# A change to a kernel

A Trainium2 kernel in raw Bass. Each change is traced through the code before it is run; then its result is given, and at the end why.

## The inputs

From the reference program:

~~~python
kernel_name = 'mk_sandwich_d2_jaxref_r8_f052e8'
~~~

The reference program's inputs, by name, type and shape:

~~~text
L0_attn_x: float32 [1, 2048, 256]
L0_attn_q_w: float32 [256, 256]
L0_attn_k_w: float32 [256, 256]
L0_attn_v_w: float32 [256, 256]
L0_attn_q_b: float32 [256]
L0_attn_k_b: float32 [256]
L0_attn_v_b: float32 [256]
L0_attn_out_w: float32 [256, 256]
L0_attn_out_b: float32 [256]
L0_ffn_gate_w: float32 [16, 256]
L0_ffn_w_gate_up: float32 [16, 256, 352]
L0_ffn_w_down: float32 [16, 176, 256]
L0_ffn_shared_gate_up: float32 [256, 704]
L0_ffn_shared_down: float32 [352, 256]
L1_attn_w_qkv: float32 [256, 8192]
L1_attn_w_z: float32 [256, 4096]
L1_attn_w_b: float32 [256, 32]
L1_attn_w_a: float32 [256, 32]
L1_attn_conv_w: float32 [4, 8192]
L1_attn_dt_bias: float32 [32]
L1_attn_A_log: float32 [32]
L1_attn_norm_w: float32 [128]
L1_attn_w_out: float32 [4096, 256]
L1_ffn_gate_w: int32 [1024, 256]
L1_ffn_gate_scale: float32 [1024]
L1_ffn_up_w: int32 [1024, 256]
L1_ffn_up_scale: float32 [1024]
L1_ffn_down_w: int32 [256, 1024]
L1_ffn_down_scale: float32 [256]
~~~

## The kernel

This version passes the check below. Parts that the changes do not touch are left out, as marked.

~~~python
from contextlib import ExitStack
import concourse.bass as bass
from concourse import mybir
F32 = mybir.dt.float32
BF16 = mybir.dt.bfloat16
U32 = mybir.dt.uint32
I32 = mybir.dt.int32
ALU = mybir.AluOpType
ACT = mybir.ActivationFunctionType
AX = mybir.AxisListType
ds = bass.ds
P = 128
T = 2048
D = 256
NT = T // P
KD = D // P
LN_EPS = 1e-5
HEADS, DH = 16, 16
# ... lines 19 to 25 left out
ROUTED_TILES = (T * 2 - EXPERTS) // P + EXPERTS
# ... lines 27 to 31 left out
def flat(ap):
    names = "abcde"[: len(ap.shape) - 1]
    return ap.rearrange(f"p {' '.join(names)} -> p ({' '.join(names)})")
class Core:
    def __init__(self, nc, ctx):
        self.nc, self.ctx, self.n = nc, ctx, 0
# ... lines 38 to 41 left out
        self.identb = self.sb(ctx, "identb", [P, P], BF16)
        self.ones = self.sb(ctx, "ones_row", [1, P], F32)
        self.norm = {n: self.sem(ctx, "norm_" + n) for n in (
            "stats_done", "var_done", "rstd_done", "scaled", "added", "turned", "copied", "stored")}
        self.counted = dict.fromkeys(self.norm, 0)
    def sb(self, ctx, name, shape, dt):
        return ctx.enter_context(self.nc.sbuf_tensor(name, shape, dt))
    def ps(self, ctx, name, shape, dt=F32):
        return ctx.enter_context(self.nc.psum_tensor(name, shape, dt))
    def sem(self, ctx, name):
        return ctx.enter_context(self.nc.semaphore(name))
def setup(c, x_dram):
    nc = c.nc
    with ExitStack() as ctx:
        x_in = c.sem(ctx, "x_in")
        ident0 = c.sem(ctx, "ident_zeroed")
        ident1 = c.sem(ctx, "ident_made")
# ... lines 59 to 64 left out
        def _(pool):
# ... lines 66 to 68 left out
            pool.affine_select(out=c.ident[:, :], in_=c.ident[:, :], compare_op=ALU.not_equal, fill=1.0,
                               base=0, pattern=[[-1, P]], channel_multiplier=1).then_inc(ident1, 1)
            pool.wait_ge(ident1, 1)
            pool.tensor_copy(c.identb[:, :], c.ident[:, :])
def norm_phase(c, tag, add_branch, want_t=True, out_dram=None, normed=None):
    nc = c.nc
    rounds = (1 if add_branch else 0) + (1 if want_t else 0)
    with ExitStack() as ctx:
# ... lines 77 to 82 left out
        stats_done, var_done, rstd_done, scaled, added, turned, copied, stored = c.norm.values()
# ... lines 84 to 90 left out
        def _(dve):
            def normalise(src, r):
# ... lines 93 to 100 left out
                with dve.Fori(0, NT) as t:
                    dve.tensor_scalar(normed[:, ds(t, 1), :].rearrange("p a s -> p (a s)"),
                                      src[:, ds(t, 1), :].rearrange("p a s -> p (a s)"),
                                      mv[:, ds(t, 1), 0:1].rearrange("p a s -> p (a s)"), rstd[:, ds(t, 1)],
                                      ALU.subtract, ALU.mult).then_inc(scaled, 1)
# ... lines 106 to 131 left out
def transpose_tiles(c, block, src, dst, tp, ready, ready_base, turned, copied, was=0):
    @block.tensor
    def _(pe):
        for i in range(NT // 2):
# ... lines 136 to 143 left out
            last.then_inc(turned, 1)
    @block.scalar
    def _(act):
        for i in range(NT // 2):
            act.wait_ge(turned, was + i + 1)
            out = dst[:, :, 2 * i * P:(2 * i + 2) * P].rearrange("p k (j c) -> p j k c", j=2)
            act.activation(out, tp[i % 2][:, :, :, :], ACT.Copy).then_inc(copied, 1)
def qkv_phase(c, QT, KT, V, w_dram, bias_dram, rope_dram):
    nc = c.nc
    with ExitStack() as ctx:
        W = flat(c.Y[:, 0:6, :]).rearrange("p (k n) -> p k n", k=KD)
        bias = c.sb(ctx, "qkv_bias", [1, 3 * D], F32)
# ... lines 156 to 167 left out
        loaded = c.sem(ctx, "qkv_loaded")
        xs_free = c.sem(ctx, "xs_free")
        xs_ready = c.sem(ctx, "xs_ready")
        qkv_free = c.sem(ctx, "qkv_free")
        qkv_done = c.sem(ctx, "qkv_done")
        rope_step = c.sem(ctx, "rope_step")
        hi_done = c.sem(ctx, "hi_done")
        rest_done = c.sem(ctx, "rest_done")
        mid_done = c.sem(ctx, "mid_done")
        lo_done = c.sem(ctx, "lo_done")
        q_stacked = c.sem(ctx, "q_stacked")
        k_stacked = c.sem(ctx, "k_stacked")
        tp_done = c.sem(ctx, "stack_tp_done")
        tp_copied = c.sem(ctx, "stack_tp_copied")
        block = ctx.enter_context(nc.Block())
        @block.sync
        def _(sp):
            sp.dma_start(W, w_dram).then_inc(loaded, 16)
            sp.dma_start(bias[:, :], bias_dram).then_inc(loaded, 16)
# ... lines 187 to 195 left out
        def _(pe):
# ... lines 197 to 199 left out
            with pe.Fori(0, NT // 2) as i:
                for j in range(2):
# ... lines 202 to 209 left out
                    for s, stacked in ((0, q_stacked), (1, k_stacked)):
                        pe.wait_ge(stacked, t + 1)
                        for half in range(2):
                            pe.wait_ge(tp_copied, 4 * t + 2 * s + half + 1)
# ... lines 214 to 219 left out
        def _(act):
            act.sem_inc(tp_copied, 4)
            with act.Fori(0, NT // 2) as i:
                for j in range(2):
                    t = 2 * i + j
                    act.wait_ge(qkv_done, t + 1)
                    act.activation(V[:, ds(t, 1), :, :].rearrange("p a h d -> p (a h d)"), v_ps[j][:, 0:D],
                                   ACT.Copy).then_inc(xs_free, 1)
                    act.wait_ge(rest_done, 2 * t + 1)
                    act.activation(flat(hi), flat(rest), ACT.Copy).then_inc(hi_done, 1)
                    act.wait_ge(rest_done, 2 * t + 2)
                    act.activation(flat(mid), flat(rest), ACT.Copy).then_inc(mid_done, 1)
# ... lines 232 to 236 left out
                    for s, dst in ((0, QT), (1, KT)):
                        for half in range(2):
                            act.wait_ge(tp_done, 4 * t + 2 * s + half + 1 + 4)
                            act.activation(dst[0:SPLIT_ROWS, 8 * half:8 * half + 8, ds(t * P, P)],
                                           tp[2 * s + half][0:SPLIT_ROWS, :, :], ACT.Copy).then_inc(tp_copied, 1)
        @block.vector
        def _(dve):
            dve.sem_inc(qkv_free, 2)
            half = DH // 2
            dve.memset(KT[SPLIT_ROWS:SCORE_ROWS, :, :], 1.0)
            dve.wait_ge(loaded, 48)
            with dve.Fori(0, NT // 2) as i:
                for j in range(2):
# ... lines 250 to 256 left out
                    dve.tensor_tensor(rot[:, :, half:DH], src[:, :, 0:half], table(1, half, half),
                                      ALU.mult).then_inc(qkv_free, 1)
# ... lines 259 to 261 left out
                    dve.tensor_tensor(rest, rest, hi, ALU.subtract).then_inc(rest_done, 1)
                    dve.wait_ge(mid_done, t + 1)
                    dve.tensor_tensor(lo[:, :, :], rest, mid, ALU.subtract).then_inc(lo_done, 1)
# ... lines 265 to 270 left out
def attention_phase(c, QT, KT, V):
# ... lines 272 to 277 left out
    with ExitStack() as ctx:
# ... lines 279 to 290 left out
        s = {n: c.sem(ctx, n) for n in (
            "pad_set", "v_staged_sem", "ring_filled", "ring_read", "sc_done", "exp_done", "pv_done", "max_step",
# ... lines 293 to 321 left out
        def _(pe):
# ... lines 323 to 336 left out
            def scores(e, u):
# ... lines 338 to 340 left out
                if e:
                    pe.wait_ge(s["exp_done"], 2 * (e - 1) + u + 1)
# ... lines 343 to 346 left out
            def weigh(e):
                h, kt = divmod(e, NT)
                pe.wait_ge(s["exp_done"], 2 * e + 2)
# ... lines 350 to 393 left out
        def _(act):
            for t in range(LAST):
                e = t - LAG
                if 0 <= e < STEPS:
                    for u in range(2):
# ... lines 399 to 401 left out
                        act.activation(probs[:, e % 2, u * 2 * BQ:(u + 1) * 2 * BQ], flat(sc[u][:, :, :]),
                                       ACT.Exp, scale=float(DH) ** -0.5).then_inc(s["exp_done"], 1)
                if e >= NT and e % NT == 0:
# ... lines 405 to 407 left out
                    act.activation(out_sb[:, :], o_ps[:, :], ACT.Copy).then_inc(s["o_copied"], 1)
# ... lines 409 to 416 left out
        def _(sp):
            for h in range(HEADS):
                sp.wait_ge(s["max_copied"], h + 1)
                for part in range(MAX_ROWS):
                    row = SPLIT_ROWS + part
                    dst = QT[row:row + 1, h:h + 1, :].rearrange("r a (t c) -> r (a t) c", t=NT)
                    sp.dma_start(dst, max_t[part * NT:(part + 1) * NT, :]).then_inc(s["rows_in"], 16)
        @block.vector
        def _(dve):
            dve.memset(max_parts[:, MAX_ROWS:, :], 0.0)
            links = 2 * MAX_ROWS - 1
            def split_maxima(i):
# ... lines 429 to 432 left out
                if i:
                    dve.wait_ge(s["ring_filled"], number["rows", i - 1, 0] + 1)
                for part in range(MAX_ROWS - 1):
                    dve.tensor_copy(max_parts[:, part, :], neg_max[:, :]).then_inc(s["max_step"], 1)
                    dve.wait_ge(s["max_step"], links * i + 2 * part + 2)
                    dve.tensor_tensor(neg_max[:, :], neg_max[:, :], max_parts[:, part, :], ALU.subtract
                                      ).then_inc(s["max_step"], 1)
                    dve.wait_ge(s["max_step"], links * i + 2 * part + 3)
# ... lines 441 to 465 left out
def projection_phase(c, w_dram, bias_dram):
    nc = c.nc
    with ExitStack() as ctx:
        W = c.sb(ctx, "out_w", [P, KD, D], F32)
        bias = c.sb(ctx, "out_bias", [1, D], F32)
        ps = [c.ps(ctx, f"proj_ps{i}", [P, 512]) for i in range(2)]
        loaded = c.sem(ctx, "out_w_loaded")
        done = c.sem(ctx, "proj_done")
        copied = c.sem(ctx, "proj_copied")
        block = ctx.enter_context(nc.Block())
        @block.sync
        def _(sp):
            sp.dma_start(W[:, :, :], w_dram).then_inc(loaded, 16)
            sp.dma_start(bias[:, :], bias_dram).then_inc(loaded, 16)
        @block.tensor
        def _(pe):
            pe.wait_ge(loaded, 32)
            for t in range(NT):
# ... lines 484 to 488 left out
                pe.matmul(ps[t % 2][:, 0:D], c.ones[:, :], bias[:, :], start=False, stop=True).then_inc(done, 1)
        @block.scalar
        def _(act):
            for t in range(NT):
                act.wait_ge(done, t + 1)
                act.activation(c.Y[:, t, :], ps[t % 2][:, 0:D], ACT.Copy).then_inc(copied, 1)
def turn_phase(c, tag):
    with ExitStack() as ctx:
        tp = [c.ps(ctx, f"{tag}_tp{i}", [P, 2, KD, P]) for i in range(2)]
        turned = c.sem(ctx, f"{tag}_turned")
        copied = c.sem(ctx, f"{tag}_copied")
        block = ctx.enter_context(c.nc.Block())
        transpose_tiles(c, block, c.Y, c.XT, tp, None, 0, turned, copied)
def moe_phase(c, normed, a):
# ... lines 503 to 509 left out
    with ExitStack() as ctx:
# ... lines 511 to 516 left out
        before = f("before", [P, P])
# ... lines 518 to 551 left out
        s = {n: c.sem(ctx, "moe_" + n) for n in names}
        x_in = [c.sem(ctx, f"moe_x_in{i}") for i in range(AHEAD)]
        y_out = [c.sem(ctx, f"moe_y_out{i}") for i in range(4)]
        gathered = [c.sem(ctx, f"moe_gathered{i}") for i in range(GROUPS)]
# ... lines 556 to 565 left out
        def _(sp):
# ... lines 567 to 570 left out
            sp.dma_start(a["rows_dram"].rearrange("(n p) d -> p n d", p=P),
                         yo[0][:, :].unsqueeze(1).broadcast_to([P, ROUTED_TILES, D])).then_inc(s["zero_in"], 16)
# ... lines 573 to 691 left out
        def _(act):
            act.wait_ge(s["shifted"], 1)
            act.activation(flat(scores[:, :, :]), flat(logits[:, :, :]), ACT.Exp)
            act.activation(flat(top[:, :, :]), flat(top[:, :, :]), ACT.Exp).then_inc(s["exped"], 1)
            def copy_x(u):
# ... lines 697 to 700 left out
                act.activation(flat(xt[i % 2][:, :, :]), xt_ps[i % 2][:, 0:D], ACT.Copy).then_inc(s["x_copied"], 1)
            def copy_y(u):
# ... lines 703 to 711 left out
                act.activation(out, y_ps[n % 2][:, 0:D], ACT.Copy).then_inc(s["y_copied"], 1)
# ... lines 713 to 724 left out
        def _(dve):
            n = [0]
            def linked(ins):
                n[0] += 1
                ins.then_inc(s["link"], 1)
                dve.wait_ge(s["link"], n[0])
# ... lines 731 to 734 left out
            def running_sums(bufs, along):
                for i, step in enumerate((1, 2, 4, 8)):
                    src, dst = bufs[i % 2], bufs[(i + 1) % 2]
# ... lines 738 to 802 left out
def ffn_phase(c, wg_dram, wu_dram, wd_dram, gs_dram, us_dram, ds_dram):
# ... lines 804 to 806 left out
    with ExitStack() as ctx:
# ... lines 808 to 816 left out
        s = {n: c.sem(ctx, n) for n in (
# ... lines 818 to 823 left out
        def _(sp):
# ... lines 825 to 828 left out
            sp.dma_start(out_scale[:, :], ds_dram.broadcast_to([P, D])).then_inc(s["ffn_in"], 16)
# ... lines 830 to 863 left out
        def _(dve):
            dve.wait_ge(s["ffn_in"], 96)
            for i in range(3):
                dve.tensor_scalar(w[:, i, :], wq[:, i, :], ZERO_POINT, None, ALU.subtract
                                  ).then_inc(s["dequantised"], 1)
            with dve.Fori(0, NB // 2) as i:
                for j in range(2):
                    b = 2 * i + j
                    for m in range(FT):
# ... lines 873 to 875 left out
                        dve.scalar_tensor_tensor(ht[j][:, m, :], u_ps[m % 2][:, :], scale[:, 1, m:m + 1],
                                                 sg[m % 2][:, :], ALU.mult, ALU.mult).then_inc(s["hidden_done"], 1)
                    for q in range(B // P):
                        dve.wait_ge(s["ffn_y_done"], (B // P) * b + q + 1)
                        dve.tensor_tensor(c.Y[:, ds((B // P) * b + q, 1), :].rearrange("p a d -> p (a d)"),
                                          y_ps[q % 2][:, 0:D], out_scale[:, :], ALU.mult
                                          ).then_inc(s["ffn_y_free"], 1)
HK, HV, DK = 16, 32, 128
VH = HV // HK
KCONV = 4
QC = 4
QT_ = QC * P
NQ = NT // QC
NM = QC * VH
GM = NM // 2
CH = 2 + VH
BLK = 32
# ... lines 893 to 899 left out
N_QUADS = HK * NQ
N_CHUNKS = N_QUADS * QC
DEPTH = 4
SLOTS = 16
CONV = {8: [(0, 0)], 9: [(0, 1), (1, 0)], 10: [(0, 2), (1, 1)], 11: [(1, 2), (2, 0)], 12: [(2, 1)],
        13: [(3, 0), (2, 2)], 14: [(3, 1)], 15: [(3, 2)]}
CONV_NO = {step: i + 1 for i, step in enumerate(x for slot in sorted(CONV) for x in CONV[slot])}
N_CONV = len(CONV_NO)
FIRST_ROWS = range(BLK - 1, 11, -1)
# ... lines 909 to 924 stand in the diff
            sp.dma_start(W[:, :, :], a["w_ab"]).then_inc(s["ab_in"], 16)
# ... lines 926 to 931 stand in the diff
            def linked(ins):
                n[0] += 1
                ins.then_inc(s["masks_done"], 1)
                pool.wait_ge(s["masks_done"], n[0])
            for name in ("upto", "after", "ones"):
                linked(pool.memset(tab[name], 1.0))
            linked(pool.memset(tab["neg"], -30000.0))
            linked(pool.memset(tab["half"], 0.5))
            linked(pool.memset(tab["mhalf"], -0.5))
            linked(pool.memset(flat(tab["unit"]), 0.0))
            sel = lambda ap, pattern, base, mult, op: linked(pool.affine_select(
                out=ap, in_=ap, compare_op=op, fill=0.0, base=base, pattern=pattern, channel_multiplier=mult))
# ... lines 944 to 949 stand in the diff
                                          pattern=[[4, NM], [-1, BLK]], channel_multiplier=0))
        @block.tensor
        def _(pe):
            pe.wait_ge(s["ab_in"], 64)
            for t in range(NT):
                for k in range(KD):
# ... lines 956 to 966 stand in the diff
                ins.then_inc(s["act_link"], 1)
                act.wait_ge(s["act_link"], n)
            act.wait_ge(s["ab_in"], 64)
            linked(act.activation(bias[:, 1, :], bias[:, 1, :], ACT.Exp), 1)
            act.wait_ge(s["gate_link"], 3)
            linked(act.activation(flat(tmp[:, :, :]), flat(tmp[:, :, :]), ACT.Exp), 2)
            linked(act.activation(flat(tab["nbeta"]), flat(tab["nbeta"]), ACT.Exp), 3)
            linked(act.activation(flat(tmp[:, :, :]), flat(tmp[:, :, :]), ACT.Ln, bias=1.0), 4)
# ... lines 975 to 980 stand in the diff
                ins.then_inc(s["gate_link"], 1)
                dve.wait_ge(s["gate_link"], n)
            heads = lambda ap: ap.unsqueeze(1).broadcast_to([P, NT, HV])
            dve.wait_ge(s["ab_done"], 1)
            for i in range(2):
                half = slice(8 * i, 8 * i + 8)
                dve.tensor_scalar(tab["nbeta"][:, half, :], ab[i][:, :, 0:HV], -1.0, None, ALU.mult)
                last = dve.tensor_tensor(y[:, half, :], ab[i][:, :, HV:2 * HV],
                                         bias[:, 0, :].unsqueeze(1).broadcast_to([P, 8, HV]), ALU.add)
            linked(last, 1)
            linked(dve.tensor_scalar(tmp[:, :, :], y[:, :, :], -1.0, None, ALU.mult), 2)
            linked(dve.tensor_tensor(tmp[:, :, :], tmp[:, :, :], y[:, :, :], ALU.min), 3)
            dve.wait_ge(s["act_link"], 4)
# ... lines 994 to 1012 stand in the diff
        tab["norm_w"] = f("norm_w", [P, 1])[:, :]
        tab["neg"] = f("neg", [P, P], BF16)[:, :]
# ... lines 1015 to 1020 stand in the diff
    nc = c.nc
    with ExitStack() as ctx:
        f = lambda name, shape, dt=F32: c.sb(ctx, "dl_" + name, shape, dt)
        weights = [f(f"weights{i}", [P, W_ALL]) for i in range(2)]
        raw = f("raw", [P, CH, KCONV - 1 + QT_])
        cv = f("conv", [P, CH, QT_])
        kq_ = [f(f"kq{i}", [P, 2, QT_]) for i in range(DEPTH)]
        kt_ = [f(f"k_tok{i}", [P, QC, DK]) for i in range(DEPTH)]
        vr_ = [f(f"v_scaled{i}", [P, QC, VH, DK]) for i in range(3)]
        attn_ = [f(f"attn{i}", [P, NM, P]) for i in range(DEPTH)]
        sn_ = [f(f"s{i}", [P, QC, VH]) for i in range(DEPTH)]
        snd_ = [f(f"s_decayed{i}", [P, QC, VH]) for i in range(DEPTH)]
        qe_ = [f(f"q_eps{i}", [P, QC]) for i in range(DEPTH)]
        zn_ = [f(f"z_gate{i}", [P, QC, VH, DK]) for i in range(2)]
        lm_ = [f(f"lm{i}", [P, NM, P]) for i in range(2)]
        W_ = [f(f"inverse{i}", [P, NM, P]) for i in range(2)]
        Yt = f("inverse_t", [P, NM, P])
        Z1 = f("merge32", [P, NM, BLK])
        Z2 = f("merge64", [P, NM, 2 * BLK])
# ... lines 1040 to 1046 stand in the diff
        norm_k = f("norm_k", [P, QC])
        rn = f("inv_nsq", [P, QC])
        S = f("state", [P, VH, DK])
        r0 = f("r", [P, VH, DK])
        v2 = f("v2", [P, VH, DK])
        v3 = f("v3", [P, VH, DK])
        tq = [f(f"q_state{i}", [P, VH, DK]) for i in range(2)]
        on = [f(f"core{i}", [P, VH, DK]) for i in range(2)]
        ms = [f(f"meansq{i}", [P, VH]) for i in range(2)]
        osc = [f(f"out_scale{i}", [P, VH]) for i in range(2)]
        gated = [f(f"gated{i}", [P, VH, DK]) for i in range(2)]
        gt = [f(f"gated_t{i}", [P, VH, P]) for i in range(2)]
        ra = c.ps(ctx, "rec_a", [P, 2, VH, DK])
        rb = c.ps(ctx, "rec_b", [P, 2, VH, DK])
        gy = c.ps(ctx, "gate_y_ps", [P, 2, VH * DK])
        PB = [c.ps(ctx, f"prep{i}", [P, 4, P]) for i in range(3)]
# ... lines 1063 to 1069 stand in the diff
        s = {n: c.sem(ctx, "dn_" + n) for n in names}
        block = ctx.enter_context(nc.Block())
        def proj_w(kh, k, lo, n):
            w = weights[kh % 2][:, 0:W_CONV].rearrange("p (k m) -> p k m", k=KD)
            return w[:, k, lo * DK:(lo + n) * DK]
        def tap(kh, m, k):
            return weights[kh % 2][:, W_CONV + KCONV * m + k:W_CONV + KCONV * m + k + 1]
        def w_out(kh):
            return weights[kh % 2][:, W_OUT:W_ALL].rearrange("p (h n) -> p h n", h=VH)
        def x_cols(k, q, lo, n):
            return c.XT[:, k, QT_ * q + lo:QT_ * q + lo + n]
        def head_of(quad):
            return divmod(quad, NQ)
        def per_head(ap):
            return ap.unsqueeze(2).broadcast_to([P, VH, DK])
        def quads_of(n):
            return [x if 0 <= x < N_QUADS else None for x in (n, n - 1, n - 2, n - 3)]
        def chunk_of(n, slot):
            return QC * (n - 3) + slot // 4 - QC // 2
        def is_chunk(g):
            return 0 <= g < N_CHUNKS
        PERIODS = range(N_QUADS + 4)
        @block.sync
        def _(sp):
            def weights_in(kh):
                if kh >= 2:
                    sp.wait_ge(s["y_done"], QC * NQ * (kh - 1))
                    sp.wait_ge(s["z_mm"], 2 * NQ * (kh - 1))
                    sp.wait_ge(s["conv_step"], N_CONV * NQ * (kh - 1))
                sp.dma_start(weights[kh % 2][:, :], a["w_delta"][kh, :, :]).then_inc(s[f"landed{kh % 2}"], 16)
            def blocks_out(p):
# ... lines 1101 to 1103 left out
                for d in range(BLOCKS):
                    rows = slice(BLK * d, BLK * (d + 1))
                    sp.dma_start(a["lm_dram"][:, d, :, :].rearrange("m j i -> j m i"), lm_[p % 2][rows, :, rows]
# ... lines 1107 to 1113 left out
            def blocks_in(i):
# ... lines 1115 to 1117 left out
                for cq in range(4):
                    dst = a["xs_dram"].rearrange("m d (c q) j -> q (m d) c j", q=4)[cq]
                    sp.dma_start(dst, Xs[BLK * cq:BLK * (cq + 1), :, :]).then_inc(s["x_out"], 16)
                sp.wait_ge(s["x_out"], 64 * (i + 1))
                if i:
                    sp.wait_ge(s["merge_mm"], 6 * i - 1)
                for d in range(BLOCKS):
# ... lines 1125 to 1130 stand in the diff
            for n in PERIODS:
# ... lines 1132 to 1137 stand in the diff
                    weights_in((n + 1) // NQ)
        @block.tensor
        def _(pe):
            def turn_kq(n, p, i):
                pe.wait_ge(s["silu_done"], 4 * p + 2)
                if i == 0:
                    pe.wait_ge(s["raw_done"], 5 * p + 5)
                elif n >= 3:
                    pe.wait_ge(s["z_done"], 2 * (n - 3) + 1)
                else:
                    pe.wait_ge(s["raw_done"], 5 * p + 3)
                for j in range(2):
                    for x in range(2):
                        last = pe.transpose(PB[i][:, 2 * j + x, :], kq_[p % DEPTH][:, x, (2 * i + j) * P:(2 * i + j + 1) * P],
# ... lines 1152 to 1158 stand in the diff
                    pe.wait_ge(s["raw_done"], 5 * p + 4)
# ... lines 1160 to 1166 stand in the diff
                pe.wait_ge(s["silu_done"], 4 * p + 4)
                if n >= 3:
                    pe.wait_ge(s["merge_out"], 7 * (n - 3) + 6 + i)
                for j in range(2):
                    for h in range(VH):
                        last = pe.transpose(IB[i][:, (2 * j + h) * P:(2 * j + h + 1) * P], cv[:, 2 + h, (2 * i + j) * P:(2 * i + j + 1) * P],
                                            c.ident[:, :])
                last.then_inc(s["tv_mm"], 1)
            def products(p, i):
                if i == 0:
                    pe.wait_ge(s["keys_done"], 4 * p + 4)
                else:
                    pe.wait_ge(s["exp_done"], 2 * p + 1)
                kq = kq_[p % DEPTH]
                for j in range(2):
                    cols = slice((2 * i + j) * P, (2 * i + j + 1) * P)
                    last = pe.matmul(PB[1 + i][:, 2 * j:2 * j + 2, :], kq[:, 0, cols], kq[:, :, cols], start=True, stop=True)
                last.then_inc(s["pr_mm"], 1)
            def project(n, m):
                kh, q = head_of(n)
                if q == 0:
                    pe.wait_ge(s[f"landed{kh % 2}"], 16 * (kh // 2 + 1))
                if m == 3:
                    pe.wait_ge(s["raw_done"], 5 * n + 2)
                elif n and m == 0:
                    pe.wait_ge(s["exp_done"], 2 * n)
                elif n:
                    pe.wait_ge(s["attn_done"], 2 * (n - 1) + m)
                bank = PB[m % 3]
                for k in range(KD):
                    last = pe.matmul(flat(bank[:, :, :]), proj_w(kh, k, m, 1), x_cols(k, q, 0, QT_), start=(k == 0),
                                     stop=(k == KD - 1))
                last.then_inc(s["f_mm"], 1)
            def project_z(n, i, u):
                kh, q = head_of(i)
                if n < N_QUADS:
                    pe.wait_ge(s["raw_done"], 5 * n + 3 + u)
                elif n == N_QUADS:
                    pe.wait_ge(s["attn_done"], 2 * (n - 1) + u + 1)
# ... lines 1206 to 1212 left out
            def turn_blocks(n, i):
                pe.wait_ge(s["y_in"], 64 * (i + 1))
                for b in range(2):
                    if n <= N_QUADS:
                        pe.wait_ge(s["vr_done"], 2 * (n - 1) + b + 1)
# ... lines 1218 to 1252 left out
            def state_products(g):
# ... lines 1254 to 1256 left out
                kq, cols = kq_[r % DEPTH], slice(ch * P, (ch + 1) * P)
# ... lines 1258 to 1285 left out
            def project_out(g):
                kh = g // (QC * NQ)
                pe.wait_ge(s["gt_copied"], g + 1)
                pe.wait_ge(s["w_scaled"], kh + 1)
# ... lines 1290 to 1294 left out
            for n in PERIODS:
                front, prep, merge, late = quads_of(n)
# ... lines 1297 to 1336 left out
        def _(act):
            def state_q(g):
                r, ch = divmod(g, QC)
                kh, q = head_of(r)
# ... lines 1341 to 1345 left out
            def copy_gated(g):
                act.wait_ge(s["gt_done"], g + 1)
                act.activation(flat(gt[g % 2][:, :, :]), gy[:, 0, :], ACT.Copy).then_inc(s["gt_copied"], 1)
            def mean_square(g):
# ... lines 1350 to 1356 left out
                act.activation(osc[g % 2][:, :], ms[g % 2][:, :], ACT.Identity, scale=1.0 / DK,
                               bias=qe_[r % DEPTH][:, ch:ch + 1]).then_inc(s["osc_in"], 1)
            def keys(p, i):
                act.wait_ge(s["tk_mm"], 2 * p + i + 1)
                bank = PB[i][:, :, :].rearrange("p (j x) d -> p j x d", x=2)
# ... lines 1362 to 1367 left out
                last.then_inc(s["keys_done"], 1)
                act.activation(kt_[p % DEPTH][:, 2 * i:2 * i + 2, :], bank[:, :, 0, :], ACT.Copy).then_inc(s["keys_done"], 1)
            def exponents(p, g):
                act.wait_ge(s["d_mm"], 2 * p + g + 1)
                act.activation(flat(attn_[p % DEPTH][:, GM * g:GM * g + GM, :]),
                               flat(PB[2 if g == 0 else 0][:, :, :]), ACT.Exp).then_inc(s["exp_done"], 1)
# ... lines 1374 to 1380 left out
            def projected(n, m):
                kh = n // NQ
                act.wait_ge(s["f_mm"], 4 * n + m + 1)
                bank = flat(PB[m % 3][:, :, :])
                if n and m >= 2:
                    act.wait_ge(s["tv_mm"], 2 * n)
                act.activation(raw[:, m, KCONV - 1:], bank, ACT.Copy)
                act.activation(cv[:, m, :], bank, ACT.Copy, scale=tap(kh, m, KCONV - 1)).then_inc(s["raw_done"], 1)
# ... lines 1389 to 1392 left out
            def silu_z(i, u):
                act.wait_ge(s["z_mm"], 2 * i + u + 1)
                if i >= 2:
                    act.wait_ge(s["gated_done"], QC * (i - 1))
# ... lines 1397 to 1403 left out
            def scale_out(kh):
                act.wait_ge(s[f"landed{kh % 2}"], 16 * (kh // 2 + 1))
                act.activation(w_out(kh), w_out(kh), ACT.Copy, scale=tab["norm_w"]).then_inc(s["w_scaled"], 1)
            act.wait_ge(s["zeroed"], 1)
            for n in PERIODS:
                front, prep, merge, late = quads_of(n)
                for slot in range(SLOTS):
# ... lines 1411 to 1424 left out
                    if merge is not None and slot == 11:
                        copy_blocks(merge)
                    if front is not None:
                        if slot == 4:
                            halo(front)
                        if slot == 6 and front % NQ == 2:
                            scale_out(front // NQ)
                        if slot in (5, 7, 9, 12):
                            projected(front, (5, 7, 9, 12).index(slot))
                        if slot == 13:
                            silu(front, 0)
                            silu(front, 1)
                    if merge is not None and slot == 14:
                        silu_z(merge, 0)
                    if front is not None and slot == 15:
                        silu(front, 2)
                        silu(front, 3)
        @block.gpsimd
        def _(pool):
            steps = [0]
            def solve_row(i):
                c0 = i // 4
                out = tmp[:, c0:NM, 0:i]
                pool.tensor_tensor(out, L[:, 0:i, i].unsqueeze(1).broadcast_to([P, NM - c0, i]),
                                   Xs[:, c0:NM, i:i + 1].broadcast_to([P, NM - c0, i]), ALU.mult
# ... lines 1450 to 1452 left out
                pool.tensor_tensor(Xs[:, c0:NM, 0:i], Xs[:, c0:NM, 0:i], out, ALU.add).then_inc(s["solve_step"], 1)
# ... lines 1454 to 1460 left out
                pool.wait_ge(s["solve_step"], steps[0])
                pool.wait_ge(s["l_in"], 64 * (p + 1))
            def flush_blocks():
                pool.tensor_scalar(Xs[:, :, :], Xs[:, :, :], GRID, GRID, ALU.add, ALU.subtract).then_inc(s["solve_step"], 1)
                steps[0] += 1
            def norm(p):
                pool.wait_ge(s["scal"], 4 * p + 1)
# ... lines 1468 to 1481 stand in the diff
            for n in PERIODS:
                front, prep, merge, late = quads_of(n)
                if merge is not None:
                    for i in LAST_ROWS:
                        solve_row(i)
                if is_chunk(chunk_of(n, 0)):
                    root(chunk_of(n, 0))
                if merge is not None:
# ... lines 1490 to 1497 stand in the diff
                    start_blocks(prep)
                for i in FIRST_ROWS:
                    if i == ROOT_ROW and is_chunk(chunk_of(n, 8)):
                        root(chunk_of(n, 8))
                    if prep is not None:
                        solve_row(i)
                if is_chunk(chunk_of(n, 12)):
                    root(chunk_of(n, 12))
        @block.vector
        def _(dve):
            def residual(g):
                r, ch = divmod(g, QC)
                kh, q = head_of(r)
                dve.wait_ge(s["ks_done"], g + 1)
                for h in range(VH):
                    last = dve.scalar_tensor_tensor(r0[:, h, :], ra[:, 0, h, :],
                                                    tab["neg_decay"][:, QC * q + ch, VH * kh + h:VH * kh + h + 1],
                                                    vr_[r % 3][:, ch, h, :], ALU.mult, ALU.add)
                last.then_inc(s["r_done"], 1)
            def corrections(g):
                r, ch = divmod(g, QC)
                dve.wait_ge(s["u_done"], g + 1)
                dve.tensor_tensor(v3[:, :, :], rb[:, 0, :, :], per_head(snd_[r % DEPTH][:, ch, :]), ALU.mult
                                  ).then_inc(s["v_done"], 1)
                dve.tensor_tensor(v2[:, :, :], rb[:, 0, :, :], per_head(sn_[r % DEPTH][:, ch, :]), ALU.mult
                                  ).then_inc(s["v_done"], 1)
            def new_state(g):
                r, ch = divmod(g, QC)
                kh, q = head_of(r)
                dve.wait_ge(s["chunk_mm"], 2 * g + 1)
                for h in range(VH):
                    last = dve.scalar_tensor_tensor(S[:, h, :], S[:, h, :],
                                                    tab["chunk_decay"][:, QC * q + ch, VH * kh + h:VH * kh + h + 1],
                                                    ra[:, 0, h, :], ALU.mult, ALU.subtract)
# ... lines 1532 to 1535 left out
            def gate(g):
                r, ch = divmod(g, QC)
# ... lines 1538 to 1548 left out
            def key_norms(p):
                dve.wait_ge(s["keys_done"], 4 * p + 3)
# ... lines 1551 to 1554 left out
            def key_scales(p):
                kh, q = head_of(p)
                tiles, heads = slice(QC * q, QC * (q + 1)), slice(VH * kh, VH * (kh + 1))
                dve.wait_ge(s["scal"], 4 * p + 2)
                dve.tensor_tensor(sn_[p % DEPTH][:, :, :], tab["nbeta"][:, tiles, heads],
                                  rn[:, :].unsqueeze(2).broadcast_to([P, QC, VH]), ALU.mult).then_inc(s["scal"], 1)
                dve.wait_ge(s["scal"], 4 * p + 3)
                dve.tensor_tensor(snd_[p % DEPTH][:, :, :], sn_[p % DEPTH][:, :, :], tab["decay_after"][:, tiles, heads],
                                  ALU.mult).then_inc(s["scal"], 1)
            def flush(p, g):
                dve.wait_ge(s["exp_done"], 2 * p + g + 1)
                part = flat(attn_[p % DEPTH][:, GM * g:GM * g + GM, :])
                dve.tensor_scalar(part, part, TINY, TINY, ALU.max, ALU.subtract).then_inc(s["flushed"], 1)
            def scale_v(p, i):
                dve.wait_ge(s["tv_mm"], 2 * p + i + 1)
                dve.wait_ge(s["norm_done"], p + 1)
                dve.tensor_tensor(vr_[p % 3][:, 2 * i:2 * i + 2, :, :],
                                  IB[i][:, :].rearrange("p (c h d) -> p c h d", c=2, h=VH),
                                  norm_k[:, 2 * i:2 * i + 2].unsqueeze(2).unsqueeze(3).broadcast_to([P, 2, VH, DK]),
                                  ALU.mult).then_inc(s["vr_done"], 1)
            def lower(p, i):
                dve.wait_ge(s["pr_mm"], 2 * p + i + 1)
# ... lines 1577 to 1586 left out
            def weigh(p, i):
                part = attn_[p % DEPTH][:, GM * i:GM * i + GM, :].rearrange("p (j h) d -> p j h d", j=2)
                qk = PB[1 + i][:, :, :].rearrange("p (j x) d -> p j x d", x=2)[:, :, 1, :]
                dve.wait_ge(s["lm_done"], 2 * p + i + 1)
                dve.tensor_tensor(part, part, qk.unsqueeze(2).broadcast_to([P, 2, VH, P]), ALU.mult
                                  ).then_inc(s["attn_done"], 1)
            def convolve(n, m, k):
                kh = n // NQ
# ... lines 1595 to 1598 left out
                dve.scalar_tensor_tensor(cv[:, m, :], raw[:, m, k:k + QT_], tap(kh, m, k), cv[:, m, :],
                                         ALU.mult, ALU.add).then_inc(s["conv_step"], 1)
# ... lines 1601 to 1604 left out
            def merged32_left(i):
                dve.wait_ge(s["merge_mm"], 6 * i + 3)
                for b in range(2):
                    rows = slice(64 * b + 32, 64 * b + 64)
                    settle(Z1[rows, :, :], columns(IB[b], rows, BLK)).then_inc(s["merge_out"], 1)
            def merged32_right(i):
                W = W_[i % 2]
                dve.wait_ge(s["merge_mm"], 6 * i + 4)
                settle(W[0:32, :, 32:64], columns(IB[0], slice(0, 32), BLK)).then_inc(s["merge_out"], 1)
                settle(Yt[32:64, :, 0:32], columns(IB[0], slice(32, 64), BLK)).then_inc(s["merge_out"], 1)
                settle(W[64:96, :, 96:128], columns(IB[1], slice(64, 96), BLK)).then_inc(s["merge_out"], 1)
            def merged64_left(i):
                dve.wait_ge(s["merge_mm"], 6 * i + 5)
                settle(Z2[64:128, :, :], columns(IB[0], slice(64, 128), 64)).then_inc(s["merge_out"], 1)
            def merged64_right(i):
                dve.wait_ge(s["merge_mm"], 6 * i + 6)
                settle(W_[i % 2][0:64, :, 64:128], columns(IB[1], slice(0, 64), 64)).then_inc(s["merge_out"], 1)
# ... lines 1622 to 1625 left out
            for n in PERIODS:
                front, prep, merge, late = quads_of(n)
# ... lines 1628 to 1669 left out
def program(nc, a, out, only=None, upto=None):
    with ExitStack() as ctx:
        c = Core(nc, ctx)
        setup(c, a["x"])
        if only in (None, "attn"):
            norm_phase(c, "ln0", add_branch=False)
            with ExitStack() as attn:
                QT = c.sb(attn, "q_t", [P, HEADS, T], BF16)
# ... lines 1678 to 1686 left out
        if only in (None, "moe"):
            with ExitStack() as moe:
                rows = c.sb(moe, "moe_rows", [P, NT, D], F32)
# ... lines 1690 to 1697 left out
        if only in (None, "gdn"):
# ... lines 1699 to 1707 left out
def layout(inputs):
    import numpy as np
    def rows(w, parts):
# ... lines 1711 to 1715 left out
    out["out_w"] = rows(g["L0_attn_out_w"].T, KD)
    out["out_b"] = g["L0_attn_out_b"][None]
    inv = (1.0 / np.float32(10000.0) ** (np.arange(0, DH, 2, dtype=np.float32) / np.float32(DH))).astype(np.float32)
    angle = np.arange(T, dtype=np.float32)[:, None] * inv[None]
# ... lines 1720 to 1722 left out
    out["gate_w"] = rows(g["L0_ffn_gate_w"].T, KD)
# ... lines 1724 to 1729 left out
    kd = HK * DK
    w_qkv, w_z = g["L1_attn_w_qkv"], g["L1_attn_w_z"]
    conv, w_o = g["L1_attn_conv_w"], g["L1_attn_w_out"]
    heads = []
    for h in range(HK):
        cols = [slice(h * DK, (h + 1) * DK), slice(kd + h * DK, kd + (h + 1) * DK)]
        cols += [slice(2 * kd + (VH * h + j) * DK, 2 * kd + (VH * h + j + 1) * DK) for j in range(VH)]
        zcols = slice(VH * h * DK, VH * (h + 1) * DK)
        w = rows(np.concatenate([w_qkv[:, x] for x in cols] + [w_z[:, zcols]], 1), KD).reshape(P, -1)
        taps = np.stack([conv[:, x].T for x in cols], 1).reshape(P, -1)
        heads.append(np.concatenate([w, taps, rows(w_o[zcols], VH).reshape(P, -1)], 1))
    out["w_delta"] = np.stack(heads)
    out["w_ab"] = rows(np.concatenate([g["L1_attn_w_b"], g["L1_attn_w_a"]], 1), KD)
# ... lines 1743 to 1745 left out
    out["ffn_g"] = rows(g["L1_ffn_gate_w"].T, KD).reshape(P, -1)
    out["ffn_u"] = rows(g["L1_ffn_up_w"].T, KD).reshape(P, -1)
    out["ffn_d"] = rows(g["L1_ffn_down_w"].T, FT).reshape(P, -1)
    out["ffn_gs"] = np.ascontiguousarray(g["L1_ffn_gate_scale"].reshape(FT, P).T)
    out["ffn_us"] = np.ascontiguousarray(g["L1_ffn_up_scale"].reshape(FT, P).T)
    out["ffn_ds"] = g["L1_ffn_down_scale"][None]
    return out
def kernel(**inputs):
    import concourse.bacc as _bacc
    from concourse.bass_utils import run_bass_kernel_spmd as _run
    nc = _bacc.Bacc("TRN2", target_bir_lowering=False, num_devices=1)
    arrays, aps = {}, {}
# ... lines 1758 to 1763 stand in the diff
        aps[name] = nc.dram_tensor(name, (ROUTED_TILES * P, D), F32).ap()
    out = nc.dram_tensor("out_0", (T, D), F32, kind="ExternalOutput").ap()
    program(nc, aps, out)
    r = _run(nc, [arrays], core_ids=[0])
    return r.results[0]["out_0"].reshape(1, T, D)
~~~

## The check

Each version is built for the chip and then run in the instruction-level simulator with its race detector on. The run must end, and the outputs must be finite and agree with the reference within bounds. A version can fail by a data race, a semaphore race, a deadlock, NaN or inf, wrong values, a read of memory that it has not written, or a refusal by the build. The simulator fills memory that was never written with NaN and refuses most reads of bytes that still belong to an earlier tile.

## Change 1, to the kernel above

~~~diff
--- before.py
+++ after.py
@@ -909,16 +909,23 @@
 LAST_ROWS = range(11, 0, -1)
 ROOT_ROW = 22
 SOLVE_STEPS = 2 + 2 * (BLK - 1)
+PARTS_G = 3
+DECAY_ROWS = PARTS_G * (1 + GM)
 def delta_tables(c, tab, a):
     nc = c.nc
     with ExitStack() as ctx:
         W = c.sb(ctx, "w_ab", [P, KD, 2 * HV], F32)
         bias = c.sb(ctx, "gate_bias", [P, 2, HV], F32)
+        g = c.sb(ctx, "gate_g", [P, NT, HV], F32)
+        parts = c.sb(ctx, "gate_parts", [P, NT, PARTS_G, HV], BF16)
+        turned = c.sb(ctx, "gate_parts_t", [PARTS_G * HV, T], BF16)
         y = c.sb(ctx, "gate_y", [P, NT, HV], F32)
         tmp = c.sb(ctx, "gate_tmp", [P, NT, HV], F32)
         ab = [c.ps(ctx, f"ab_ps{i}", [P, NT // 2, 2 * HV]) for i in range(2)]
         sums = [c.ps(ctx, f"sum_ps{i}", [P, NT, HV]) for i in range(3)]
-        s = {n: c.sem(ctx, n) for n in ("ab_in", "ab_done", "gate_link", "act_link", "summed", "masks_done")}
+        turn_ps = c.ps(ctx, "gate_turn", [P, T], BF16)
+        s = {n: c.sem(ctx, n) for n in ("ab_in", "ab_done", "gate_link", "act_link", "summed", "masks_done",
+                                        "parts_turned", "parts_copied", "parts_out")}
         block = ctx.enter_context(nc.Block())
         @block.sync
         def _(sp):
@@ -926,6 +933,14 @@
             sp.dma_start(bias[:, 0, :], a["dt_bias"].broadcast_to([P, HV])).then_inc(s["ab_in"], 16)
             sp.dma_start(bias[:, 1, :], a["a_log"].broadcast_to([P, HV])).then_inc(s["ab_in"], 16)
             sp.dma_start(tab["norm_w"], a["norm_w"]).then_inc(s["ab_in"], 16)
+            sp.wait_ge(s["parts_copied"], 2)
+            for part in range(PARTS_G):
+                for h in range(VH):
+                    rows = (part * VH + h) * HK
+                    dst = a["sums_dram"][:, :, h, part, :].rearrange("(k q) c i -> k (q c) i", k=HK)
+                    sp.dma_start(dst, turned[rows:rows + HK, :].rearrange("k (t i) -> k t i", t=NT)
+                                 ).then_inc(s["parts_out"], 16)
+            sp.wait_ge(s["parts_out"], 16 * PARTS_G * VH)
         @block.gpsimd
         def _(pool):
             n = [0]
@@ -944,6 +959,12 @@
             sel(tab["upto"], [[1, P]], 0, -1, ALU.is_ge)
             sel(tab["after"], [[-1, P]], 0, 1, ALU.is_gt)
             sel(tab["neg"], [[-1, P]], 0, 1, ALU.is_gt)
+            for i in range(2):
+                linked(pool.memset(tab[f"own{i}"], 1.0))
+                linked(pool.memset(tab[f"sums{i}"], -1.0))
+                cols = tab[f"sums{i}"].rearrange("r (a m) c -> r a m c", m=GM)
+                for base, step, mult in ((-3, -3, 1), (5, 3, -1)):
+                    sel(cols, [[0, QC // 2], [step, GM], [0, P]], base, mult, ALU.is_ge)
             for cq in range(4):
                 rows = tab["unit"][BLK * cq:BLK * (cq + 1), :, :]
                 linked(pool.affine_select(out=rows, in_=rows, compare_op=ALU.not_equal, fill=1.0, base=cq,
@@ -956,11 +977,16 @@
                     last = pe.matmul(ab[t // 8][:, t % 8, :], c.XT[:, k, t * P:(t + 1) * P], W[:, k, :],
                                      start=(k == 0), stop=(k == KD - 1))
             last.then_inc(s["ab_done"], 1)
-            pe.wait_ge(s["masks_done"], 14)
+            pe.wait_ge(s["masks_done"], 22)
             pe.wait_ge(s["gate_link"], 7)
             for i, m in enumerate(("upto", "after", "ones")):
-                last = pe.matmul(flat(sums[i][:, :, :]), tab[m], flat(tab["g"]), start=True, stop=True)
+                last = pe.matmul(flat(sums[i][:, :, :]), tab[m], flat(g[:, :, :]), start=True, stop=True)
             last.then_inc(s["summed"], 1)
+            pe.wait_ge(s["gate_link"], 14)
+            for t in range(NT):
+                last = pe.transpose(turn_ps[0:PARTS_G * HV, t * P:(t + 1) * P],
+                                    parts[:, t, :, :].rearrange("p a b -> p (a b)"), c.identb[:, :])
+            last.then_inc(s["parts_turned"], 1)
         @block.scalar
         def _(act):
             def linked(ins, n):
@@ -975,6 +1001,9 @@
             act.wait_ge(s["summed"], 1)
             for i, name in enumerate(("neg_decay", "decay_after", "chunk_decay")):
                 linked(act.activation(flat(tab[name]), flat(sums[i][:, :, :]), ACT.Exp), 5 + i)
+            act.wait_ge(s["parts_turned"], 1)
+            half = slice(0, T // 2)
+            act.activation(turned[:, half], turn_ps[0:PARTS_G * HV, half], ACT.Copy).then_inc(s["parts_copied"], 1)
         @block.vector
         def _(dve):
             def linked(ins, n):
@@ -994,19 +1023,29 @@
             linked(dve.scalar_tensor_tensor(y[:, :, :], y[:, :, :], 0.0, tmp[:, :, :], ALU.max, ALU.add), 4)
             dve.tensor_scalar(tab["nbeta"], tab["nbeta"], 1.0, None, ALU.add)
             linked(dve.tensor_scalar(y[:, :, :], y[:, :, :], -1.0, None, ALU.mult), 5)
-            linked(dve.tensor_tensor(tab["g"], y[:, :, :], heads(bias[:, 1, :]), ALU.mult), 6)
+            linked(dve.tensor_tensor(g[:, :, :], y[:, :, :], heads(bias[:, 1, :]), ALU.mult), 6)
             linked(dve.reciprocal(tab["nbeta"], tab["nbeta"]), 7)
             linked(dve.tensor_scalar(tab["nbeta"], tab["nbeta"], -1.0, None, ALU.mult), 8)
+            dve.wait_ge(s["summed"], 1)
+            linked(dve.tensor_copy(tmp[:, :, :].rearrange("p t (h k) -> p t h k", h=VH),
+                                   sums[0][:, :, :].rearrange("p t (k h) -> p t h k", h=VH)), 9)
+            for part in range(PARTS_G - 1):
+                linked(dve.tensor_copy(parts[:, :, part, :], tmp[:, :, :]), 10 + 2 * part)
+                linked(dve.tensor_tensor(tmp[:, :, :], tmp[:, :, :], parts[:, :, part, :], ALU.subtract), 11 + 2 * part)
+            linked(dve.tensor_copy(parts[:, :, PARTS_G - 1, :], tmp[:, :, :]), 14)
             dve.wait_ge(s["act_link"], 7)
-            linked(dve.tensor_scalar(tab["neg_decay"], tab["neg_decay"], -1.0, None, ALU.mult), 9)
+            linked(dve.tensor_scalar(tab["neg_decay"], tab["neg_decay"], -1.0, None, ALU.mult), 15)
             dve.memset(tab["neg_decay"][:, 0, :], 0.0)
             dve.memset(tab["chunk_decay"][:, 0, :], 0.0)
             dve.tensor_scalar(tab["norm_w"], tab["norm_w"], -1.0, None, ALU.mult)
+            dve.wait_ge(s["parts_turned"], 1)
+            half = slice(T // 2, T)
+            dve.tensor_copy(turned[:, half], turn_ps[0:PARTS_G * HV, half]).then_inc(s["parts_copied"], 1)
 def delta_phase(c, a):
     with ExitStack() as outer:
         f = lambda name, shape, dt=F32: c.sb(outer, "t_" + name, shape, dt)
         tab = {}
-        for name in ("g", "nbeta", "neg_decay", "decay_after", "chunk_decay"):
+        for name in ("nbeta", "neg_decay", "decay_after", "chunk_decay"):
             tab[name] = f(name, [P, NT, HV])[:, :, :]
         for name in ("upto", "after", "ones"):
             tab[name] = f(name, [P, P])[:, :]
@@ -1015,6 +1054,9 @@
         tab["half"] = f("half", [P, QC])[:, :]
         tab["mhalf"] = f("mhalf", [P, VH])[:, :]
         tab["unit"] = f("unit", [P, NM, BLK])[:, :, :]
+        for i in range(2):
+            tab[f"own{i}"] = f(f"own{i}", [DECAY_ROWS, 2, P], BF16)[:, :, :]
+            tab[f"sums{i}"] = f(f"sums{i}", [DECAY_ROWS, NM, P], BF16)[:, :, :]
         delta_tables(c, tab, a)
         delta_heads(c, tab, a)
 def delta_heads(c, tab, a):
@@ -1040,7 +1082,6 @@
         L = f("blocks_l", [P, BLK, BLK])
         Xs = f("blocks_x", [P, NM, BLK])
         tmp = f("blocks_tmp", [P, NM, BLK])
-        gu = f("g_upto", [P, NM, P])
         junk = f("junk", [P, 12, DK], BF16)
         sumsq = f("sumsq", [P, 2, QC])
         nsq = f("nsq", [P, QC])
@@ -1063,7 +1104,7 @@
         IB = [c.ps(ctx, f"merge_ps{i}", [P, 4 * P]) for i in range(2)]
         names = ("landed0", "landed1", "y_done", "z_mm", "conv_step", "lm_done", "l_in", "lm_out",
                  "solve_step", "y_in", "x_out", "merge_mm", "zeroed", "silu_done", "z_done", "raw_done",
-                 "tk_mm", "gu_done", "keys_done", "d_mm", "exp_done", "tv_mm", "vr_done", "pr_mm", "attn_done",
+                 "tk_mm", "rows0", "rows1", "keys_done", "d_mm", "exp_done", "tv_mm", "vr_done", "pr_mm", "attn_done",
                  "f_mm", "merge_out", "yt_copied", "state_done", "ks_done", "r_done", "u_done", "v_done",
                  "tq_done", "chunk_mm", "gated_done", "y_added", "gt_done", "gt_copied", "w_scaled", "osc_in",
                  "scal", "norm_done", "root_done", "flushed")
@@ -1125,6 +1166,14 @@
                     rows = slice(BLK * d, BLK * (d + 1))
                     sp.dma_start(Yt[rows, :, rows], a["xs_dram"][:, d, :, :].rearrange("m c j -> c m j")
                                  ).then_inc(s["y_in"], 16)
+            def decay_rows(p):
+                if p >= 2:
+                    sp.wait_ge(s["d_mm"], 2 * (p - 1))
+                rows = a["sums_dram"][p, :, :, :, :]
+                sp.dma_start(tab[f"sums{p % 2}"][0:PARTS_G, :, :], rows.rearrange("c h a i -> a (c h) i")
+                             ).then_inc(s[f"rows{p % 2}"], 16)
+                sp.dma_start(tab[f"own{p % 2}"][PARTS_G:, :, :],
+                             rows.rearrange("(g c) h a i -> (c h a) g i", g=2)).then_inc(s[f"rows{p % 2}"], 16)
             sp.wait_ge(s["zeroed"], 1)
             for kh in range(2):
                 weights_in(kh)
@@ -1132,6 +1181,8 @@
                 front, prep, merge, late = quads_of(n)
                 if merge is not None:
                     blocks_in(merge)
+                if front is not None:
+                    decay_rows(front)
                 if prep is not None:
                     blocks_out(prep)
                 if n % NQ == NQ - 1 and n >= 2 * NQ - 1 and n + 1 < N_QUADS:
@@ -1152,7 +1203,7 @@
                                             c.ident[:, :])
                 last.then_inc(s["tk_mm"], 1)
             def decays(n, p, g):
-                pe.wait_ge(s["gu_done"], p + 1)
+                pe.wait_ge(s[f"rows{p % 2}"], 32 * (p // 2 + 1))
                 if g == 0 and n >= 3:
                     pe.wait_ge(s["z_done"], 2 * (n - 3) + 2)
                 elif g == 0:
@@ -1160,7 +1211,8 @@
                 else:
                     pe.wait_ge(s["keys_done"], 4 * p + 2)
                 bank = PB[2 if g == 0 else 0]
-                pe.matmul(flat(bank[:, :, :]), tab["after"], flat(gu[:, GM * g:GM * g + GM, :]), start=True, stop=False)
+                pe.matmul(flat(bank[:, :, :]), tab[f"own{p % 2}"][:, g, :], flat(tab[f"sums{p % 2}"][:, GM * g:GM * g + GM, :]),
+                          start=True, stop=False)
                 pe.matmul(bank[:, :, :], c.identb[:, :], tab["neg"].unsqueeze(1).broadcast_to([P, GM, P]),
                           start=False, stop=True).then_inc(s["d_mm"], 1)
             def turn_v(n, p, i):
@@ -1468,14 +1520,6 @@
                 if p:
                     pool.wait_ge(s["vr_done"], 2 * p)
                 pool.tensor_tensor(norm_k[:, :], nsq[:, :], tab["half"], ALU.pow).then_inc(s["norm_done"], 1)
-            def gates(n):
-                kh, q = head_of(n)
-                if n:
-                    pool.wait_ge(s["d_mm"], 2 * n)
-                gsl = tab["g"][:, QC * q:QC * (q + 1), VH * kh:VH * (kh + 1)].unsqueeze(3).broadcast_to([P, QC, VH, P])
-                mask = tab["upto"].unsqueeze(1).unsqueeze(1).broadcast_to([P, QC, VH, P])
-                pool.tensor_tensor(gu[:, :, :].rearrange("p (c h) i -> p c h i", c=QC), gsl, mask, ALU.mult
-                                   ).then_inc(s["gu_done"], 1)
             def root(g):
                 pool.wait_ge(s["osc_in"], 2 * g + 2)
                 pool.tensor_tensor(osc[g % 2][:, :], osc[g % 2][:, :], tab["mhalf"], ALU.pow).then_inc(s["root_done"], 1)
@@ -1490,8 +1534,6 @@
                     flush_blocks()
                 if prep is not None:
                     norm(prep)
-                if front is not None:
-                    gates(front)
                 if is_chunk(chunk_of(n, 4)):
                     root(chunk_of(n, 4))
                 if prep is not None:
@@ -1758,6 +1800,7 @@
     for name, arr in layout(inputs).items():
         arrays[f"in_{name}"] = arr
         aps[name] = nc.dram_tensor(f"in_{name}", arr.shape, mybir.dt.from_np(arr.dtype), kind="ExternalInput").ap()
+    aps["sums_dram"] = nc.dram_tensor("sums_dram", (N_QUADS, QC, VH, PARTS_G, P), BF16).ap()
     aps["lm_dram"] = nc.dram_tensor("lm_dram", (NM, BLOCKS, BLK, BLK), F32).ap()
     aps["xs_dram"] = nc.dram_tensor("xs_dram", (NM, BLOCKS, BLK, BLK), F32).ap()
     for name in ("rows_dram", "back_dram"):
~~~

### Trace

1. Hunks in order.
- Constants: `PARTS_G = 3`, `DECAY_ROWS = 3*(1+4) = 15` (`GM = 4`, `NM = 8`).
- `delta_tables`: new SBUF `g`, `parts` [128,16,3,32] bf16, `turned` [96,2048] bf16; PSUM `turn_ps` [128,2048] bf16; semaphores `parts_turned`, `parts_copied`, `parts_out`.
- SP: six DMAs `turned` → `sums_dram`.
- Pool: memsets and selects on `own{i}`, `sums{i}`, counted on `masks_done`.
- PE: wait 14 → 22, reads `g`, 16 transposes into `turn_ps`.
- ACT: copies the first half of `turn_ps`.
- DVE: reads `sums[0]`, splits into three parts, `gate_link` 9..15, copies the second half.
- `tab["g"]` dropped; `own{i}` [15,2,128], `sums{i}` [15,8,128] added.
- `gu`, `gu_done` and `gates` removed; `rows0`, `rows1` added.
- SP `decay_rows(front)`; PE `decays` waits on `rows`, uses a K=15 matmul.
- DRAM `sums_dram` (64,4,2,3,128) bf16.

2. Does `masks_done` reach 22? Old count: 3+1+1+1+1 memsets, 3 selects, 4 unit selects = 14, matching the old constant. New per `i`: 2 memsets and 2 `sel`, so 8 more, 22. The wait is exact and every Pool step is `linked`.

3. PSUM space in `delta_tables`. `ab`: 8×64×4 = 2048 B, two banks. `sums`: 16×32×4 = 2048 B, three banks. `turn_ps`: 2048×2 = 4096 B, two banks. Total 14336 B of 16384 B, seven banks of eight. In `delta_heads`, `gu` (4096 B) goes, `tab["g"]` (2048 B) goes, and 2×(512+2048) = 5120 B arrive; SBUF shrinks by 1024 B.

4. Transposes. Input `parts[:, t]` is [128,96] bf16, identity `identb` bf16, output [96,128] bf16 at byte 256·t: t=0 at 0, t=7 at 1792..2047, t=8 at 2048, t=15 at 3840..4095. No output crosses a bank. The Trainium skill, "PSUM — Partial Sum Buffer", states that transposes write the input dtype and that 2-byte outputs land correctly with unit step, even runs and 4-byte starts; 128 elements at 256·t meet that. `pe.wait_ge(gate_link, 14)` follows the last write of `parts` (links 10, 12, 14). Only `last` increments `parts_turned`; matmuls complete in program order, so one increment covers all 16.

5. Do the two copies out of `turn_ps` collide? ACT reads columns 0..1023 = bytes 0..2047, the first bank; DVE reads 1024..2047 = bytes 2048..4095, the second. Both wait `parts_turned` ≥ 1. The five banks before it are whole, so the halves fall on separate banks. They write disjoint columns of `turned`, and SP waits for the full `parts_copied` 2.

6. The new reader of `sums[0]`. ACT: `act.wait_ge(s["summed"], 1)`, then `linked(act.activation(flat(tab[name]), flat(sums[i]...), ACT.Exp), 5 + i)`; i=0 reads all of `sums[0]`, one bank, 128 partitions. DVE: `dve.wait_ge(s["summed"], 1)`, then `dve.tensor_copy(tmp..., sums[0]...)`, the same bank and partitions. Does anything order the two? DVE's waits before the copy are `act_link` 4, `gate_link` up to 8 and `summed` 1; `act_link` 4 precedes ACT's Exp of `sums[0]`, which signals 5. `dve.wait_ge(s["act_link"], 7)` stands after link 14, five instructions too late. ACT's waits before its read are `ab_in`, `gate_link` 3, `act_link` 4 and `summed` 1; none involves link 9. Both engines are released by the same increment of `summed`. The Trainium skill, "PSUM — Partial Sum Buffer", states that two engines on one bank and quadrant at once raise `PSUM_COLLISION`, a ScalarE read against a VectorE read included, and that colliding readers get wrong data. The pair is unordered on every schedule: a PSUM bank conflict.

7. Is the write to `tmp` at link 9 safe? ACT's last use of `tmp` is the Ln at `act_link` 4, waited on by DVE; DVE's read at link 4 is completed by its own wait. The chain 9..14 alternates copy and subtract with a wait after each. `neg_decay` at link 15 comes after `act_link` 7. That part holds.

8. Layout of `turned`. `tmp` column h·16+k holds head 2k+h; a row of `turned` is part·32 + h·16 + k = (part·2+h)·16 + k, which equals `rows`: 0,16,...,80, last slice 80..95. Destination index (k q) = 4k+q matches `head_of`, and (q c) = tile t. Strides: c steps 768 elements, quad 3072 = 4·768, so (q c) merges. `parts_out` is waited at the full 96 before the phase ends.

9. `decay_rows` shapes. `sums[0:3]` ← "a (c h) i" = [3,8,128]; h steps 384, c 768, mergeable. `own[3:15]` ← "(c h a) g i": a 128, h 384, c 768, 12 rows, g 1536; shape [12,2,128]. The regions left to Pool are `own[0:3]` = 1.0 and `sums[3:15]`. Selects on `sums`: first keeps r−3−3m ≥ 0, second keeps 5+3m−r ≥ 0, so rows 3+3m..5+3m keep −1 in column group m: m=0 rows 3..5, m=3 rows 12..14. The product at [j, m, i] is cum[i] − cum[j] for member m of group g, where the old form gave the sum of g over j < t ≤ i, the same value for i ≥ j. For j > i the difference is positive and `neg` adds −30000; its size depends on the inputs, which are not printed. All 15 rows of both operands are written before the first matmul.

10. Semaphores `rows0/1`. p=0: two DMAs, wait 32; p=1: `rows1` 32; p=2: SP waits `d_mm` ≥ 2 (both groups of quad 0), PE waits `rows0` 64; p=63: SP waits 124, PE waits `rows1` 32·32 = 1024. A later pair on the same semaphore issues only after PE has passed the earlier wait, so no count is met by the wrong DMA. `d_mm` 2(p−1) comes from period p−1, ahead of SP's wait in period p, so no cycle shows in the printed lines; the bodies of `blocks_in` waits and the PE schedule are left out.

11. Waits lost with `gates`: `pool.wait_ge(d_mm, 2n)` guarded `gu` only, which is gone. Pool's following `root` and `start_blocks` carry their own waits as printed (`osc_in`, `solve_step`, `l_in`).

12. Weighing. Counts, shapes, space and the `rows` protocol close. The one open item is step 6: ACT and DVE read the bank of `sums[0]` after the same `summed` increment with no edge between them, early in `delta_tables`, before any new DMA or decay matmul. It is structural and does not depend on timing. Overflow of the masked exponent in step 9 is only possible and comes later. The forecast is a PSUM bank conflict reported as a data race; the remaining chance of a pass lies in the detector not counting two reads.

Verdict before the run: it fails with a data race (chance of passing: 22 in 100).

### Result

The version failed with a data race.

~~~text
PsumBankConflict: PSUM bank conflict (core 0): Activation READ(sum_ps0) and the earlier DVE READ(sum_ps0) both use PSUM bank 2, partitions 0-31, and nothing orders them: the earlier instruction is DVE instruction #1943 and engine Activation is only synchronized with DVE instructions through #1941.
Prior Instruction I-14672 : DVE TensorCopy wait:S[summed]>=1 out=[dt.float32@gate_tmp_set:[[512, 128], [1, 512]]] in=[dt.float32@sum_ps0_set:[[512, 128], [32, 16], [1, 2], [2, 16]]]  update:S[gate_link]++1
Current Instruction I-14639 : ACT Activation wait:S[summed]>=1 out=[dt.float32@t_neg_decay_set:[[512, 128], [1, 512]]] in=[dt.float32@sum_ps0_set:[[512, 128], [1, 512]], 0, 1, 0] func=ActivationFunctionType.Exp  update:S[act_link]++1
~~~

## Trying a fix

Step 6 of the trace found this: DVE #1943, link 9's copy, and ACT's first Exp of `sums` read `sum_ps0` in bank 2 after the same `summed`. That Exp makes `act_link` 5, so DVE must wait for 5 before copying; ACT waits for nothing in return.

~~~diff
--- before.py
+++ after.py
@@ -1028,4 +1028,5 @@
             linked(dve.tensor_scalar(tab["nbeta"], tab["nbeta"], -1.0, None, ALU.mult), 8)
             dve.wait_ge(s["summed"], 1)
+            dve.wait_ge(s["act_link"], 5)
             linked(dve.tensor_copy(tmp[:, :, :].rearrange("p t (h k) -> p t h k", h=VH),
                                    sums[0][:, :, :].rearrange("p t (k h) -> p t h k", h=VH)), 9)
~~~

The Exp that raises `act_link` to 5 ends before DVE's copy starts, and ACT then reads only `sums[1]` and `sums[2]`, in other banks. ACT's Exps need only `summed`, which PE raises after `gate_link` 7, so no cycle arises. Increments 6 and 7 follow 5 through ACT's own waits. The two halves of `turn_ps` lie in different banks. What remains is a fault hidden later, in the new DMAs, the decay matmul or the size of the masked exponent. Chance of passing: 84 in 100.

The patched version passed the check.

The pass confirms that the wait on `act_link` 5 removes the reported conflict, and the check found no further fault; the patched version was not run on a chip. It is a cure: it orders the two reads. "Must wait for 5" is too strict, since ACT could instead wait for `gate_link` 9 before its Exps of `sums`. "ACT then reads only `sums[1]` and `sums[2]`" is false: ACT also reads `turn_ps`, after `parts_turned`. "Need only `summed`" omits `ab_in` and `gate_link` 3.

## Why change 1 failed

The deciding rule is in the Trainium skill, "PSUM — Partial Sum Buffer": two engines may not touch one bank and quadrant at once, reads against reads included. Before the change ACT alone read the bank of `sums[0]`, after PE had filled it, so the wait on `summed` was enough.

On a chip, overlapping reads would, by that page, raise `PSUM_COLLISION` and mostly return wrong data (not run).

The trace in hindsight. The forecast was right, and step 6 decided it. One count there is false: "five instructions too late"; links 9 to 14 are six DVE instructions ahead of that wait. Its list of DVE's waits also leaves out `dve.wait_ge(s["ab_done"], 1)`, a wait on PE that orders neither read behind the other. Step 7's "alternates copy and subtract" is false at its start: links 9 and 10 are both copies; the wait after each link holds. The other counts recompute: 22, 14336 B, 5120 B against 6144 B, 96, 124, 1024.

The result settles step 12's doubt: the detector counts two reads. The patched version keeps the masked exponent of step 9, only a possible fault, and the `rows` protocol of step 10; both pass in the simulator. Step 10's no-cycle finding rested on left-out lines, and step 11 assumed that the printed waits belong to `start_blocks`, whose opening lines are left out.

To carry over. When a change adds a read or write of a PSUM bank and quadrant that another engine also reads or writes, check that waits, direct or through a chain, order the two accesses. Two readers that both wait on the producer's semaphore are not ordered against each other by it.
